# A change to a kernel

A Trainium2 kernel in raw Bass. Each change is traced through the code before it is run; then its result is given, and at the end why.

## The inputs

From the reference program:

~~~python
kernel_name = 'mk_dlrm_tower_d1_rec_r8_782db6'
~~~

The reference program's inputs, by name, type and shape:

~~~text
dense_ctx: float32 [2048, 16]
ids: int32 [2048, 32]
tbl_0: float32 [125000, 64]
tbl_1: float32 [1000, 64]
tbl_2: float32 [1000, 64]
tbl_3: float32 [1250, 64]
tbl_4: float32 [12500, 64]
tbl_5: float32 [1000, 64]
tbl_6: float32 [1250, 64]
tbl_7: float32 [12500, 64]
tbl_8: float32 [1250, 64]
tbl_9: float32 [1000, 64]
tbl_10: float32 [12500, 64]
tbl_11: float32 [1250, 64]
tbl_12: float32 [125000, 64]
tbl_13: float32 [125000, 64]
tbl_14: float32 [12500, 64]
tbl_15: float32 [12500, 64]
tbl_16: float32 [1000, 64]
tbl_17: float32 [12500, 64]
tbl_18: float32 [1000, 64]
tbl_19: float32 [1250, 64]
tbl_20: float32 [1000, 64]
tbl_21: float32 [12500, 64]
tbl_22: float32 [12500, 64]
tbl_23: float32 [1250, 64]
tbl_24: float32 [1000, 64]
tbl_25: float32 [1250, 64]
tbl_26: float32 [1000, 64]
tbl_27: float32 [1000, 64]
tbl_28: float32 [1000, 64]
tbl_29: float32 [1250, 64]
tbl_30: float32 [1000, 64]
tbl_31: float32 [1250, 64]
W_top1: float32 [544, 512]
b_top1: float32 [512]
W_top2: float32 [512, 256]
b_top2: float32 [256]
W_top3: float32 [256, 1]
L0_rec_kernels: float32 [496, 64, 64]
~~~

## The kernel

This version passes the check below.

~~~python
from contextlib import ExitStack
import concourse.bass as bass
from concourse import mybir
B, F, D = 2048, 32, 64
DENSE, H1, H2 = 16, 512, 256
P = 128
NQ = 8
QB = B // NQ
TILES = QB // P
STAGES = F // 2
GATHERS = 2 * TILES
GR = STAGES
XR = 2 * STAGES
IN_FLIGHT = 4
PR = 8
BR = 3
MR = 3
COLS = 4
def pair_index(i, j):
    return i * F - i * (i + 1) // 2 + j - i - 1
TURNED = [(1, 0), (1, 1), (1, 2), (2, 0), (2, 1), (2, 2), (3, 10), (3, 11)]
NT = len(TURNED) * TILES
EVEN = []
_rest = []
for _a in range(STAGES):
    for _m in range(_a):
        if (_a // COLS, _m) not in TURNED:
            _rest.append((_a, _a, _m, _m))
        if len(_rest) == 2:
            EVEN.append(sorted(_rest, key=lambda e: e[2]))
            _rest = []
    if _a % COLS == COLS - 1:
        EVEN.append([(_b - 1, _b, _b - 1, _b) for _b in (_a - 2, _a)])
NE = len(EVEN)
GROUP = 4
NG = NE // GROUP
NS = NE + NT
FIRST = [min(s for s, e in enumerate(EVEN) if any(a in d for d in e)) for a in range(STAGES)]
TURNED_AFTER = [8 + 49 * _i // 20 for _i in range(NT)]
STEPS = []
for _s in range(NE):
    STEPS.append(("even", _s))
    STEPS += [("turned", _i) for _i, _at in enumerate(TURNED_AFTER) if _at == _s]
STEP_OF = {e: s for s, e in enumerate(STEPS)}
K_AT = {}
_n = 0
for _what, _i in STEPS:
    if _what == "even":
        K_AT[_what, _i] = _n
        _n += 2
    elif _i % TILES == 0:
        K_AT[_what, _i // TILES] = _n
        _n += COLS
NK = _n
LAST_TURNED = {c: max(STEP_OF["turned", i] for i in range(NT) if TURNED[i // TILES][0] == c) for c, _ in TURNED}
QUADS_OF_BLOCK = 16
GROUPS_OF_BLOCK = QUADS_OF_BLOCK // GROUP
NB = NG // GROUPS_OF_BLOCK
ZTURNED, ZSHORT = NB, NB + 1
NZ = NB + 2
SUM_ROWS = F
ZLAST = SUM_ROWS + DENSE
K_LOADS = [4, 4, 8] + [16] * 7
K_OF = [n for n, size in enumerate(K_LOADS) for _ in range(size)]
STAGES_AT_ONCE = [1] + [2] * (NQ - 1)
STAGE_AHEAD_OF = [38, 42, 46, NE + 2, NE + 6, NE + 10, NE + 18, NE + 26]
AHEAD, BEHIND = {}, {}
for _a in range(STAGES):
    AHEAD.setdefault((0, max(0, FIRST[_a] - 1)), []).append(("x", 0, _a))
for _q in range(1, NQ):
    for _g, _e in ((1, ("t", 0)), (2, ("h1", 0)), (3, ("h1", 1)), (4, ("h1", 2)), (5, ("h1", 3)),
                   (7, ("h2", 0)), (8, ("h2", 1)), (10, ("y", 0))):
        BEHIND[_q, GROUP * _g + GROUP - 1] = [(_e[0], _q - 1, _e[1])]
    for _a in range(0, STAGES, 2):
        AHEAD.setdefault(divmod(NE * (_q - 1) + STAGE_AHEAD_OF[_a // 2], NE), []).append(("x", _q, _a))
ORDER = [e for q in range(NQ) for s in range(NE) for e in AHEAD.get((q, s), []) + BEHIND.get((q, s), [])] + [("t", NQ - 1, 0)]
PLACE = {e: n for n, e in enumerate(ORDER)}
SUM_BEHIND = (2, 3)
KEEP_Z = {GROUP * (GROUPS_OF_BLOCK * b + 1) - 1: b - 1 for b in range(1, NB)}
KEEP_LAST_Z = GROUP - 1
def dlrm_tower(nc, ids, tables, kmat, dense_t, w1, b1, w2, b2, w3, out):
    fp32, i32 = mybir.dt.float32, mybir.dt.int32
    ALU = mybir.AluOpType
    ACT = mybir.ActivationFunctionType
    AX = mybir.AxisListType
    ctx = ExitStack()
    with ctx:
        def sb(name, shape, dt=fp32):
            return ctx.enter_context(nc.sbuf_tensor(name, shape, dt))
        def pb(name, shape, dt=fp32):
            return ctx.enter_context(nc.psum_tensor(name, shape, dt))
        def sem(name):
            return ctx.enter_context(nc.semaphore(name))
        k_sb = sb("k_sb", [P, NK, P])
        x_t = sb("x_t", [P, XR, QB])
        gathered = sb("gathered", [P, TILES, GR, 2 * D])
        x_half = sb("x_half", [P, 2, D // 2])
        x_fold = sb("x_fold", [P, GR, TILES, 2, D // 4])
        prod = sb("prod", [P, PR, 2, 2 * QB])
        turned = sb("turned", [P, BR, 2, COLS * P])
        z_turned = sb("z_turned", [P, TILES, P])
        z_sb = sb("z_sb", [P, 2, NZ, QB])
        z_nat = sb("z_nat", [P, 2, TILES, SUM_ROWS])
        w1_sb = sb("w1_sb", [P, NZ, H1])
        w2_sb = sb("w2_sb", [P, H1 // P, H2])
        h1_sb = sb("h1_sb", [P, H1 // P, QB])
        h2_sb = sb("h2_sb", [P, H2 // P, QB])
        y_sb = sb("y_sb", [1, QB])
        idx = sb("idx", [P, NQ * STAGES * GATHERS], i32)
        ident = sb("ident", [P, P])
        sel = sb("sel", [P, 62])
        b1_sb = sb("b1_sb", [P, H1 // P])
        b2_sb = sb("b2_sb", [P, H2 // P])
        w3_sb = sb("w3_sb", [P, H2 // P])
        m_ps = pb("m_ps", [P, MR, 2, 512])
        acc = pb("acc", [P, 512])
        tr = pb("tr", [P, 2, 256])
        zeroed = sem("zeroed")
        consts_ready = sem("consts_ready")
        sel_zeroed = sem("sel_zeroed")
        z_zeroed = sem("z_zeroed")
        idx_loaded = sem("idx_loaded")
        k_loaded = [sem(f"k_loaded{n}") for n in range(len(K_LOADS))]
        small_loaded = sem("small_loaded")
        weights_loaded = sem("weights_loaded")
        dense_loaded = [sem(f"dense_loaded{r}") for r in range(2)]
        gather_landed = [sem(f"gather_landed{r}") for r in range(IN_FLIGHT)]
        tr_filled = sem("tr_filled")
        tr_kept = sem("tr_kept")
        step_done = sem("step_done")
        prod_ready = sem("prod_ready")
        reduced = sem("reduced")
        x_halved = sem("x_halved")
        x_folded = sem("x_folded")
        x_summed = sem("x_summed")
        turned_summed = sem("turned_summed")
        z_kept = sem("z_kept")
        h1_summed = sem("h1_summed")
        h1_ready = sem("h1_ready")
        h2_summed = sem("h2_summed")
        h2_ready = sem("h2_ready")
        y_summed = sem("y_summed")
        y_ready = sem("y_ready")
        y_stored = sem("y_stored")
        LAST = NQ - 1
        def place(what, q, n):
            return PLACE[what, q, n] + 1
        def place_of_stage(q, a):
            return place("x", q, a - a % STAGES_AT_ONCE[q])
        def slot(q, a):
            return (q * STAGES + a) % XR
        block = ctx.enter_context(nc.Block())
        @block.gpsimd
        def _(pool):
            nc.gpsimd.memset(ident[:], 0.0).then_inc(zeroed, 1)
            pool.wait_ge(zeroed, 1)
            nc.gpsimd.affine_select(out=ident[:], in_=ident[:], compare_op=ALU.not_equal, fill=1.0,
                                    base=0, pattern=[[-1, P]], channel_multiplier=1).then_inc(consts_ready, 1)
            pool.wait_ge(idx_loaded, 16)
            def halve(k):
                G, n = divmod(k, GATHERS)
                t, f = divmod(n, 2)
                at = gathered[:, t, G % GR, f * D:(f + 1) * D]
                pool.wait_ge(gather_landed[k % IN_FLIGHT], (k // IN_FLIGHT + 1) * 16)
                if k > 1:
                    pool.wait_ge(x_folded, k - 1)
                nc.gpsimd.tensor_tensor(x_half[:, k % 2, :], at[:, 0:D // 2], at[:, D // 2:D], ALU.add).then_inc(x_halved, 1)
            def fold(k):
                G, n = divmod(k, GATHERS)
                t, f = divmod(n, 2)
                pool.wait_ge(x_halved, k + 1)
                if n == 0 and G >= GR:
                    pool.wait_ge(x_summed, G - GR + 1)
                nc.gpsimd.tensor_tensor(x_fold[:, G % GR, t, f, :], x_half[:, k % 2, 0:D // 4],
                                        x_half[:, k % 2, D // 4:D // 2], ALU.add).then_inc(x_folded, 1)
            for k in range(NQ * STAGES * GATHERS):
                G, n = divmod(k, GATHERS)
                q, a = divmod(G, STAGES)
                t, f = divmod(n, 2)
                if k >= IN_FLIGHT:
                    halve(k - IN_FLIGHT)
                if k > IN_FLIGHT:
                    fold(k - IN_FLIGHT - 1)
                if n == 0 and G >= GR:
                    pool.wait_ge(tr_filled, place_of_stage(q - 1, a))
                    pool.wait_ge(x_halved, (G - GR + 1) * GATHERS)
                    if a // COLS in LAST_TURNED:
                        pool.wait_ge(prod_ready, (q - 1) * NS + LAST_TURNED[a // COLS] + 1)
                nc.gpsimd.indirect_dma_start(
                    out=gathered[:, t, G % GR, f * D:(f + 1) * D], out_offset=None, in_=tables[2 * (STAGES - 1 - a) + f],
                    in_offset=bass.IndirectOffsetOnAxis(ap=idx[:, k:k + 1], axis=0),
                ).then_inc(gather_landed[k % IN_FLIGHT], 16)
            for k in range(NQ * STAGES * GATHERS - IN_FLIGHT, NQ * STAGES * GATHERS):
                halve(k)
                fold(k - 1)
            fold(NQ * STAGES * GATHERS - 1)
        @block.sync
        def _(sp):
            sp.dma_start(idx[:], ids).then_inc(idx_loaded, 16)
            at = 0
            for n, size in enumerate(K_LOADS):
                sp.dma_start(k_sb[:, at:at + size, :], kmat[:, at * P:(at + size) * P].rearrange("p (d n) -> p d n", n=P)).then_inc(k_loaded[n], 16)
                at += size
            sp.dma_start(b1_sb[:], b1).then_inc(small_loaded, 16)
            sp.dma_start(b2_sb[:], b2).then_inc(small_loaded, 16)
            sp.dma_start(w3_sb[:], w3).then_inc(small_loaded, 16)
            sp.dma_start(w1_sb[:], w1.rearrange("(k p) n -> p k n", p=P)).then_inc(weights_loaded, 16)
            sp.dma_start(w2_sb[:], w2.rearrange("(k p) n -> p k n", p=P)).then_inc(weights_loaded, 16)
            sp.wait_ge(z_zeroed, 1)
            for q in range(NQ):
                if q >= 2:
                    sp.wait_ge(tr_kept, place("h1", q - 2, H1 // P - 1))
                sp.dma_start(z_sb[SUM_ROWS:ZLAST, q % 2, ZSHORT, :], dense_t[:, q * QB:(q + 1) * QB]).then_inc(dense_loaded[q % 2], 16)
                if q:
                    sp.wait_ge(tr_kept, place("y", q - 1, 0))
                    sp.dma_start(out[:, (q - 1) * QB:q * QB], y_sb[:]).then_inc(y_stored, 16)
            sp.wait_ge(y_ready, 1)
            sp.dma_start(out[:, LAST * QB:NQ * QB], y_sb[:]).then_inc(y_stored, 16)
            sp.wait_ge(y_stored, 16 * NQ)
        @block.scalar
        def _(act):
            def keep_x(q, a):
                act.wait_ge(tr_filled, place("x", q, a))
                n = STAGES_AT_ONCE[q]
                if q >= 2:
                    act.wait_ge(prod_ready, (q - 1) * NS)
                nc.scalar.activation(x_t[:, slot(q, a):slot(q, a) + n, :], tr[:, 0:n, :], ACT.Copy).then_inc(tr_kept, 1)
            def keep_h1(q, n):
                act.wait_ge(tr_filled, place("h1", q, n))
                nc.scalar.activation(h1_sb[:, n, :], tr[:, 0, :], ACT.Relu, bias=b1_sb[:, n:n + 1]).then_inc(tr_kept, 1)
            def keep_h2(q, n):
                act.wait_ge(tr_filled, place("h2", q, n))
                nc.scalar.activation(h2_sb[:, n, :], tr[:, 0, :], ACT.Relu, bias=b2_sb[:, n:n + 1]).then_inc(tr_kept, 1)
            def keep_y(q):
                act.wait_ge(tr_filled, place("y", q, 0))
                if q:
                    act.wait_ge(y_stored, 16 * q)
                nc.scalar.activation(y_sb[:], tr[0:1, 0, :], ACT.Copy).then_inc(tr_kept, 1)
            def keep_sums(q):
                act.wait_ge(tr_filled, place("t", q, 0))
                nc.scalar.activation(z_sb[:, q % 2, ZTURNED, :], tr[:, 0, :], ACT.Copy)
                nc.scalar.activation(z_sb[0:SUM_ROWS, q % 2, ZSHORT, :], tr[0:SUM_ROWS, 1, :], ACT.Copy).then_inc(tr_kept, 1)
            def keep(what, q, n):
                if what == "x":
                    keep_x(q, n)
                elif what == "t":
                    keep_sums(q)
                elif what == "h1":
                    keep_h1(q, n)
                elif what == "h2":
                    keep_h2(q, n)
                else:
                    keep_y(q)
            def keep_z(q, b):
                act.wait_ge(reduced, (q * NE + QUADS_OF_BLOCK * (b + 1)) // 2)
                nc.scalar.activation(z_sb[:, q % 2, b, :], acc[:, 0:QB], ACT.Copy).then_inc(z_kept, 1)
            def sum_turned(q, i, f):
                c, t = divmod(i, TILES)
                act.wait_ge(prod_ready, q * NS + STEP_OF["turned", i] + 1)
                for u in range(2 * COLS):
                    n = 2 * COLS * f + u
                    row = turned[:, (q * NT + i) % BR, f, u * D:(u + 1) * D]
                    last = nc.scalar.activation(row, row, ACT.Copy, accum_out=z_turned[:, t, 16 * c + n:16 * c + n + 1])
                last.then_inc(turned_summed, 1)
            def sums_due(step):
                for f in (1, 0):
                    q, at = divmod(step - SUM_BEHIND[f], NS)
                    if 0 <= q < NQ and STEPS[at][0] == "turned":
                        sum_turned(q, STEPS[at][1], f)
            act.wait_ge(small_loaded, 48)
            for q in range(NQ):
                for s, (kind, n) in enumerate(STEPS):
                    if kind == "even":
                        for what in AHEAD.get((q, n), ()):
                            keep(*what)
                        if n in KEEP_Z:
                            keep_z(q, KEEP_Z[n])
                        if q and n == KEEP_LAST_Z:
                            keep_z(q - 1, NB - 1)
                        for what in BEHIND.get((q, n), ()):
                            keep(*what)
                    sums_due(q * NS + s)
            for step in range(NQ * NS, NQ * NS + max(SUM_BEHIND)):
                sums_due(step)
            keep_z(LAST, NB - 1)
            keep_sums(LAST)
            for n in range(H1 // P):
                act.wait_ge(h1_summed, n + 1)
                nc.scalar.activation(h1_sb[:, n, :], m_ps[:, n // 2, n % 2, 0:QB], ACT.Relu,
                                     bias=b1_sb[:, n:n + 1]).then_inc(h1_ready, 1)
            for n in range(H2 // P):
                act.wait_ge(h2_summed, n + 1)
                nc.scalar.activation(h2_sb[:, n, :], m_ps[:, 2, n, 0:QB], ACT.Relu,
                                     bias=b2_sb[:, n:n + 1]).then_inc(h2_ready, 1)
            act.wait_ge(y_summed, 1)
            act.wait_ge(y_stored, 16 * LAST)
            nc.scalar.activation(y_sb[:], tr[0:1, 0, :], ACT.Copy).then_inc(y_ready, 1)
        @block.vector
        def _(dve):
            nc.vector.memset(sel[:], 0.0).then_inc(sel_zeroed, 1)
            dve.wait_ge(sel_zeroed, 1)
            nc.vector.memset(sel[0:D, 30:31], 1.0).then_inc(consts_ready, 1)
            nc.vector.memset(sel[D:P, 31:32], 1.0).then_inc(consts_ready, 1)
            nc.vector.memset(z_sb[:, :, ZSHORT, :], 0.0).then_inc(z_zeroed, 1)
            def sum_x(q, a):
                G = q * STAGES + a
                dve.wait_ge(x_folded, (G + 1) * GATHERS)
                if q >= 2 and a == 0:
                    dve.wait_ge(tr_filled, place("t", q - 2, 0))
                nc.vector.tensor_reduce(z_nat[:, q % 2, :, 2 * a:2 * a + 2], x_fold[:, G % GR, :, :, :],
                                        axis=AX.X, op=ALU.add).then_inc(x_summed, 1)
            def product(q, e):
                p, r, (one, two) = q * NS + STEP_OF["even", e], q * NE + e, EVEN[e]
                dve.wait_ge(step_done, p + 1)
                if r >= PR:
                    dve.wait_ge(reduced, (r - PR) // 2 + 1)
                m, n = slot(q, one[2]), slot(q, two[2])
                if one[2] != one[3]:
                    other = x_t[:, m:m + 4, :].rearrange("p (e u) n -> p u e n", u=2)
                elif m == n:
                    other = x_t[:, m, :].unsqueeze(1).unsqueeze(1).to_broadcast([P, 2, 2, QB])
                else:
                    other = x_t[:, m:n + 1:n - m, :].unsqueeze(1).to_broadcast([P, 2, 2, QB])
                nc.vector.tensor_tensor(prod[:, r % PR, :, :].rearrange("p u (e n) -> p u e n", e=2),
                                        m_ps[:, p % MR, :, :].rearrange("p u (e n) -> p u e n", e=2),
                                        other, ALU.mult).then_inc(prod_ready, 1)
            def turned_product(q, i):
                c, t = divmod(i, TILES)
                p, r, first = q * NS + STEP_OF["turned", i], q * NT + i, COLS * TURNED[c][0]
                if t == 0:
                    for landed in gather_landed:
                        dve.wait_ge(landed, (q * STAGES + first + COLS) * GATHERS // IN_FLIGHT * 16)
                dve.wait_ge(step_done, p + 1)
                if r >= BR:
                    dve.wait_ge(turned_summed, 2 * (r - BR + 1))
                at = (q * STAGES + first) % GR
                other = gathered[:, t, at:at + COLS, :].rearrange("p c n -> p (c n)").unsqueeze(1).to_broadcast([P, 2, COLS * P])
                nc.vector.tensor_tensor(turned[:, r % BR, :, :], m_ps[:, p % MR, :, :], other, ALU.mult).then_inc(prod_ready, 1)
            for q in range(NQ):
                for kind, n in STEPS:
                    if kind == "turned":
                        turned_product(q, n)
                        continue
                    for what, h, a in AHEAD.get((q, n), ()):
                        if what == "x":
                            for b in range(a, a + STAGES_AT_ONCE[h]):
                                sum_x(h, b)
                    product(q, n)
        @block.tensor
        def _(pe):
            pe.wait_ge(consts_ready, 3)
            def free_tr(what, q, n):
                if PLACE[what, q, n]:
                    pe.wait_ge(tr_kept, PLACE[what, q, n])
            def transpose(q, a):
                G, n = q * STAGES + a, STAGES_AT_ONCE[q]
                for landed in gather_landed:
                    pe.wait_ge(landed, (G + n) * GATHERS // IN_FLIGHT * 16)
                free_tr("x", q, a)
                for c in range(n):
                    for t in range(TILES):
                        last = nc.tensor.transpose(tr[:, c, t * P:(t + 1) * P], gathered[:, t, (G + c) % GR, :], ident[:])
                last.then_inc(tr_filled, 1)
            def sums(q):
                pe.wait_ge(turned_summed, 2 * (q + 1) * NT)
                pe.wait_ge(x_summed, (q + 1) * STAGES)
                for t in range(TILES):
                    nc.tensor.transpose(tr[:, 0, t * P:(t + 1) * P], z_turned[:, t, :], ident[:])
                for t in range(TILES):
                    last = nc.tensor.transpose(tr[0:SUM_ROWS, 1, t * P:(t + 1) * P], z_nat[:, q % 2, t, :], ident[:])
                last.then_inc(tr_filled, 1)
            def layer1(q, n, to, blocks, begin, end):
                for b in blocks:
                    last = nc.tensor.matmul(to, w1_sb[:, b, n * P:(n + 1) * P], z_sb[:, q % 2, b, :],
                                            start=(begin and b == blocks[0]), stop=(end and b == blocks[-1]))
                return last
            def layer2(n, to):
                for c in range(H1 // P):
                    last = nc.tensor.matmul(to, w2_sb[:, c, n * P:(n + 1) * P], h1_sb[:, c, :],
                                            start=(c == 0), stop=(c == H1 // P - 1))
                return last
            def layer3(to):
                for c in range(H2 // P):
                    last = nc.tensor.matmul(to, w3_sb[:, c:c + 1], h2_sb[:, c, :],
                                            start=(c == 0), stop=(c == H2 // P - 1))
                return last
            def fill(what, q, n):
                if what == "x":
                    transpose(q, n)
                    return
                free_tr(what, q, n)
                if what == "t":
                    sums(q)
                elif what == "h1":
                    if n == 0:
                        pe.wait_ge(weights_loaded, 32)
                        pe.wait_ge(z_kept, (q + 1) * NB)
                        pe.wait_ge(dense_loaded[q % 2], 16 * (q // 2 + 1))
                    layer1(q, n, tr[:, 0, :], range(NZ), True, True).then_inc(tr_filled, 1)
                elif what == "h2":
                    pe.wait_ge(tr_kept, place("h1", q, H1 // P - 1))
                    layer2(n, tr[:, 0, :]).then_inc(tr_filled, 1)
                else:
                    pe.wait_ge(tr_kept, place("h2", q, H2 // P - 1))
                    layer3(tr[0:1, 0, :]).then_inc(tr_filled, 1)
            def multiply(q, e):
                p, at = q * NS + STEP_OF["even", e], K_AT["even", e]
                if q == 0:
                    pe.wait_ge(k_loaded[K_OF[at]], 16)
                for a in range(STAGES):
                    if FIRST[a] == e and (a == STAGES - 1 or FIRST[a + 1] != e):
                        pe.wait_ge(tr_kept, place_of_stage(q, a))
                if p >= MR:
                    pe.wait_ge(prod_ready, p - MR + 1)
                for n, (a0, a1, _, _) in enumerate(EVEN[e]):
                    nc.tensor.matmul(m_ps[:, p % MR, 0, n * QB:(n + 1) * QB], k_sb[0:D, at + n, :], x_t[0:D, slot(q, a0), :],
                                     start=True, stop=True)
                    last = nc.tensor.matmul(m_ps[:, p % MR, 1, n * QB:(n + 1) * QB], k_sb[D:P, at + n, :], x_t[D:P, slot(q, a1), :],
                                            start=True, stop=True)
                last.then_inc(step_done, 1)
            def multiply_turned(q, i):
                c, t = divmod(i, TILES)
                p, at, m = q * NS + STEP_OF["turned", i], K_AT["turned", c], TURNED[c][1]
                if q == 0 and t == 0:
                    pe.wait_ge(k_loaded[K_OF[at]], 16)
                    pe.wait_ge(k_loaded[K_OF[at + COLS - 1]], 16)
                if t == 0:
                    pe.wait_ge(tr_kept, place_of_stage(q, m))
                pe.wait_ge(prod_ready, p - MR + 1)
                for f in range(2):
                    last = nc.tensor.matmul(m_ps[:, p % MR, f, :], x_t[f * D:(f + 1) * D, slot(q, m), t * P:(t + 1) * P],
                                            k_sb[f * D:(f + 1) * D, at:at + COLS, :].rearrange("p c n -> p (c n)"),
                                            start=True, stop=True)
                last.then_inc(step_done, 1)
            def reduce(q, g):
                if g % GROUPS_OF_BLOCK == 0 and (q or g):
                    pe.wait_ge(z_kept, q * NB + g // GROUPS_OF_BLOCK)
                for e in range(GROUP * g, GROUP * (g + 1)):
                    row = e % QUADS_OF_BLOCK
                    pe.wait_ge(prod_ready, q * NS + STEP_OF["even", e] + 1)
                    for c in range(4):
                        n, u = divmod(c, 2)
                        last = nc.tensor.matmul(acc[c * 32:c * 32 + 32, 0:QB], sel[:, 30 - 2 * row:62 - 2 * row],
                                                prod[:, (q * NE + e) % PR, u, n * QB:(n + 1) * QB],
                                                start=(row == 0), stop=(row == QUADS_OF_BLOCK - 1))
                    if e % 2:
                        last.then_inc(reduced, 1)
            for q in range(NQ):
                for kind, n in STEPS:
                    if kind == "turned":
                        multiply_turned(q, n)
                        continue
                    for what in AHEAD.get((q, n), ()):
                        fill(*what)
                    multiply(q, n)
                    if n % GROUP == GROUP - 1:
                        if n >= GROUP:
                            reduce(q, n // GROUP - 1)
                        elif q:
                            reduce(q - 1, NG - 1)
                    for what in BEHIND.get((q, n), ()):
                        fill(*what)
            reduce(LAST, NG - 1)
            fill("t", LAST, 0)
            pe.wait_ge(dense_loaded[LAST % 2], 16 * (LAST // 2 + 1))
            pe.wait_ge(z_kept, NQ * NB - 1)
            pe.wait_ge(prod_ready, NQ * NS)
            for n in range(H1 // P):
                layer1(LAST, n, m_ps[:, n // 2, n % 2, 0:QB], range(NB - 1), True, False)
            pe.wait_ge(tr_kept, place("t", LAST, 0))
            pe.wait_ge(z_kept, NQ * NB)
            for n in range(H1 // P):
                layer1(LAST, n, m_ps[:, n // 2, n % 2, 0:QB], (NB - 1, ZTURNED, ZSHORT), False, True).then_inc(h1_summed, 1)
            pe.wait_ge(h1_ready, H1 // P)
            for n in range(H2 // P):
                layer2(n, m_ps[:, 2, n, 0:QB]).then_inc(h2_summed, 1)
            pe.wait_ge(h2_ready, H2 // P)
            pe.wait_ge(tr_kept, len(ORDER))
            layer3(tr[0:1, 0, :]).then_inc(y_summed, 1)
def kernel(**inputs):
    import numpy as np
    import concourse.bacc as bacc
    from concourse.bass_utils import run_bass_kernel_spmd
    ids = np.asarray(inputs["ids"])
    k_in = np.asarray(inputs["L0_rec_kernels"])
    w1_in = np.asarray(inputs["W_top1"])
    ids_l = ids.reshape(NQ, TILES, P, STAGES, 2)[:, :, :, ::-1, :].transpose(2, 0, 3, 1, 4)
    k_l = np.zeros((P, NK, P), k_in.dtype)
    w1_l = np.zeros((NZ, P, H1), w1_in.dtype)
    def pair(i, j):
        p = pair_index(min(i, j), max(i, j))
        return (k_in[p] if i < j else k_in[p].T), w1_in[F + p]
    for e, doubles in enumerate(EVEN):
        b, row = divmod(e, QUADS_OF_BLOCK)
        for n, (a0, a1, u0, u1) in enumerate(doubles):
            for half, (a, u) in enumerate(((a0, u0), (a1, u1))):
                i = 2 * (STAGES - 1 - a) + half
                for t in range(2):
                    j = 2 * (STAGES - 1 - u) + t
                    if i == j or (u0 != u1 and t == half):
                        continue
                    k_l[half * D:half * D + D, K_AT["even", e] + n, t * D:t * D + D], w1_l[b, 32 * (2 * n + half) + 2 * row + t] = pair(i, j)
    for c, (block, m) in enumerate(TURNED):
        for half in range(2):
            i = 2 * (STAGES - 1 - m) + half
            for n in range(2 * COLS):
                a, t = COLS * block + n // 2, n % 2
                j = 2 * (STAGES - 1 - a) + t
                k_l[half * D:half * D + D, K_AT["turned", c] + n // 2, t * D:t * D + D], w1_l[ZTURNED, 16 * c + 8 * half + n] = pair(i, j)
    for f in range(F):
        w1_l[ZSHORT, F - 2 - 2 * (f // 2) + f % 2] = w1_in[f]
    w1_l[ZSHORT, SUM_ROWS:ZLAST] = w1_in[w1_in.shape[0] - DENSE:]
    arrays = {
        "ids": np.ascontiguousarray(ids_l).reshape(P, NQ * STAGES * GATHERS),
        "kmat": k_l.reshape(P, NK * P),
        "dense_t": np.ascontiguousarray(np.asarray(inputs["dense_ctx"]).T),
        "w1": w1_l.reshape(NZ * P, H1),
        "b1": np.ascontiguousarray(np.asarray(inputs["b_top1"]).reshape(H1 // P, P).T),
        "w2": np.ascontiguousarray(inputs["W_top2"]),
        "b2": np.ascontiguousarray(np.asarray(inputs["b_top2"]).reshape(H2 // P, P).T),
        "w3": np.ascontiguousarray(np.asarray(inputs["W_top3"]).reshape(H2 // P, P).T),
    }
    for f in range(F):
        arrays[f"tbl_{f}"] = np.ascontiguousarray(inputs[f"tbl_{f}"])
    nc = bacc.Bacc("TRN2", target_bir_lowering=False, num_devices=1)
    aps = {name: nc.dram_tensor(f"in_{name}", a.shape, mybir.dt.from_np(a.dtype), kind="ExternalInput").ap()
           for name, a in arrays.items()}
    out = nc.dram_tensor("out_y", (1, B), mybir.dt.float32, kind="ExternalOutput").ap()
    dlrm_tower(nc, aps["ids"], [aps[f"tbl_{f}"] for f in range(F)], aps["kmat"], aps["dense_t"],
               aps["w1"], aps["b1"], aps["w2"], aps["b2"], aps["w3"], out)
    r = run_bass_kernel_spmd(nc, [{f"in_{n}": a for n, a in arrays.items()}], core_ids=[0])
    return np.asarray(r.results[0]["out_y"]).reshape(B, 1)
~~~

## The check

Each version is built for the chip and then run in the instruction-level simulator with its race detector on. The run must end, and the outputs must be finite and agree with the reference within bounds. A version can fail by a data race, a semaphore race, a deadlock, NaN or inf, wrong values, a read of memory that it has not written, or a refusal by the build. The simulator fills memory that was never written with NaN and refuses most reads of bytes that still belong to an earlier tile.

## Change 1, to the kernel above

~~~diff
--- before.py
+++ after.py
@@ -13,13 +13,18 @@
 XR = 2 * STAGES
 IN_FLIGHT = 4
 PR = 8
-BR = 3
+BA = 4
+BD = 1
 MR = 3
 COLS = 4
 def pair_index(i, j):
     return i * F - i * (i + 1) // 2 + j - i - 1
-TURNED = [(1, 0), (1, 1), (1, 2), (2, 0), (2, 1), (2, 2), (3, 10), (3, 11)]
+TURNED = [(1, _m) for _m in range(4)] + [(2, _m) for _m in range(6)] + [(3, _m) for _m in range(6)]
 NT = len(TURNED) * TILES
+BY_VECTOR = [_i % 8 in (1, 3, 5) for _i in range(NT)]
+RANK = [sum(v == BY_VECTOR[_i] for v in BY_VECTOR[:_i]) for _i in range(NT)]
+NTD = sum(BY_VECTOR)
+NTA = NT - NTD
 EVEN = []
 _rest = []
 for _a in range(STAGES):
@@ -36,15 +41,19 @@
 NG = NE // GROUP
 NS = NE + NT
 FIRST = [min(s for s, e in enumerate(EVEN) if any(a in d for d in e)) for a in range(STAGES)]
-TURNED_AFTER = [8 + 49 * _i // 20 for _i in range(NT)]
-STEPS = []
-for _s in range(NE):
-    STEPS.append(("even", _s))
-    STEPS += [("turned", _i) for _i, _at in enumerate(TURNED_AFTER) if _at == _s]
-STEP_OF = {e: s for s, e in enumerate(STEPS)}
+TURNED_FIRST = [7 + _i for _i in range(8)] + [15] * 4 + [16 + _i for _i in range(8)] + [27, 28, 29, 29, 30, 30] + [31] * 6
+TURNED_LATER = [GROUP * (1 + _i * 7 // NT) + GROUP - 1 for _i in range(NT)]
+def order_of(turned_after):
+    steps = []
+    for e in range(NE):
+        steps.append(("even", e))
+        steps += [("turned", i) for i, at in enumerate(turned_after) if at == e]
+    return steps
+STEPS = [order_of(TURNED_FIRST)] + [order_of(TURNED_LATER)] * (NQ - 1)
+STEP_OF = [{e: s for s, e in enumerate(steps)} for steps in STEPS]
 K_AT = {}
 _n = 0
-for _what, _i in STEPS:
+for _what, _i in STEPS[0]:
     if _what == "even":
         K_AT[_what, _i] = _n
         _n += 2
@@ -52,28 +61,34 @@
         K_AT[_what, _i // TILES] = _n
         _n += COLS
 NK = _n
-LAST_TURNED = {c: max(STEP_OF["turned", i] for i in range(NT) if TURNED[i // TILES][0] == c) for c, _ in TURNED}
+LAST_TURNED = [{c: max(at["turned", i] for i in range(NT) if TURNED[i // TILES][0] == c) for c, _ in TURNED} for at in STEP_OF]
 QUADS_OF_BLOCK = 16
 GROUPS_OF_BLOCK = QUADS_OF_BLOCK // GROUP
 NB = NG // GROUPS_OF_BLOCK
-ZTURNED, ZSHORT = NB, NB + 1
-NZ = NB + 2
+TURNED_OF_BLOCK = P // (4 * COLS)
+ZB = len(TURNED) // TURNED_OF_BLOCK
+ZTURNED, ZSHORT = NB, NB + ZB
+NZ = NB + ZB + 1
 SUM_ROWS = F
 ZLAST = SUM_ROWS + DENSE
 K_LOADS = [4, 4, 8] + [16] * 7
 K_OF = [n for n, size in enumerate(K_LOADS) for _ in range(size)]
 STAGES_AT_ONCE = [1] + [2] * (NQ - 1)
-STAGE_AHEAD_OF = [38, 42, 46, NE + 2, NE + 6, NE + 10, NE + 18, NE + 26]
+STAGE_AHEAD_OF = [26, 30, NE + 1, NE + 5, NE + 9, NE + 13, NE + 17, NE + 21]
 AHEAD, BEHIND = {}, {}
 for _a in range(STAGES):
     AHEAD.setdefault((0, max(0, FIRST[_a] - 1)), []).append(("x", 0, _a))
 for _q in range(1, NQ):
-    for _g, _e in ((1, ("t", 0)), (2, ("h1", 0)), (3, ("h1", 1)), (4, ("h1", 2)), (5, ("h1", 3)),
-                   (7, ("h2", 0)), (8, ("h2", 1)), (10, ("y", 0))):
+    AHEAD[_q, 7] = [("xsum", _q - 1, 0)]
+    AHEAD[_q, 11] = [("t", _q - 1, 0)]
+    for _g, _e in ((2, ("h1", 0)), (3, ("h1", 1)), (4, ("h1", 2)), (5, ("h1", 3)), (6, ("h2", 0)), (7, ("h2", 1))):
         BEHIND[_q, GROUP * _g + GROUP - 1] = [(_e[0], _q - 1, _e[1])]
+    if _q > 1:
+        BEHIND[_q, GROUP - 1] = [("y", _q - 2, 0)]
     for _a in range(0, STAGES, 2):
         AHEAD.setdefault(divmod(NE * (_q - 1) + STAGE_AHEAD_OF[_a // 2], NE), []).append(("x", _q, _a))
-ORDER = [e for q in range(NQ) for s in range(NE) for e in AHEAD.get((q, s), []) + BEHIND.get((q, s), [])] + [("t", NQ - 1, 0)]
+ORDER = [e for q in range(NQ) for s in range(NE) for e in AHEAD.get((q, s), []) + BEHIND.get((q, s), [])]
+ORDER += [("y", NQ - 2, 0), ("xsum", NQ - 1, 0), ("t", NQ - 1, 0)]
 PLACE = {e: n for n, e in enumerate(ORDER)}
 SUM_BEHIND = (2, 3)
 KEEP_Z = {GROUP * (GROUPS_OF_BLOCK * b + 1) - 1: b - 1 for b in range(1, NB)}
@@ -97,8 +112,9 @@
         x_half = sb("x_half", [P, 2, D // 2])
         x_fold = sb("x_fold", [P, GR, TILES, 2, D // 4])
         prod = sb("prod", [P, PR, 2, 2 * QB])
-        turned = sb("turned", [P, BR, 2, COLS * P])
-        z_turned = sb("z_turned", [P, TILES, P])
+        turned_act = sb("turned_act", [P, BA, 2, COLS * P])
+        turned_dve = sb("turned_dve", [P, BD, 2, COLS * P])
+        z_turned = sb("z_turned", [P, 2, TILES, ZB * P])
         z_sb = sb("z_sb", [P, 2, NZ, QB])
         z_nat = sb("z_nat", [P, 2, TILES, SUM_ROWS])
         w1_sb = sb("w1_sb", [P, NZ, H1])
@@ -133,7 +149,8 @@
         x_halved = sem("x_halved")
         x_folded = sem("x_folded")
         x_summed = sem("x_summed")
-        turned_summed = sem("turned_summed")
+        summed_act = sem("summed_act")
+        summed_dve = sem("summed_dve")
         z_kept = sem("z_kept")
         h1_summed = sem("h1_summed")
         h1_ready = sem("h1_ready")
@@ -184,8 +201,8 @@
                 if n == 0 and G >= GR:
                     pool.wait_ge(tr_filled, place_of_stage(q - 1, a))
                     pool.wait_ge(x_halved, (G - GR + 1) * GATHERS)
-                    if a // COLS in LAST_TURNED:
-                        pool.wait_ge(prod_ready, (q - 1) * NS + LAST_TURNED[a // COLS] + 1)
+                    if a // COLS in LAST_TURNED[q - 1]:
+                        pool.wait_ge(prod_ready, (q - 1) * NS + LAST_TURNED[q - 1][a // COLS] + 1)
                 nc.gpsimd.indirect_dma_start(
                     out=gathered[:, t, G % GR, f * D:(f + 1) * D], out_offset=None, in_=tables[2 * (STAGES - 1 - a) + f],
                     in_offset=bass.IndirectOffsetOnAxis(ap=idx[:, k:k + 1], axis=0),
@@ -197,13 +214,15 @@
         @block.sync
         def _(sp):
             sp.dma_start(idx[:], ids).then_inc(idx_loaded, 16)
-            at = 0
-            for n, size in enumerate(K_LOADS):
-                sp.dma_start(k_sb[:, at:at + size, :], kmat[:, at * P:(at + size) * P].rearrange("p (d n) -> p d n", n=P)).then_inc(k_loaded[n], 16)
-                at += size
             sp.dma_start(b1_sb[:], b1).then_inc(small_loaded, 16)
             sp.dma_start(b2_sb[:], b2).then_inc(small_loaded, 16)
             sp.dma_start(w3_sb[:], w3).then_inc(small_loaded, 16)
+            at = 0
+            for n, size in enumerate(K_LOADS):
+                if n > 2:
+                    sp.wait_ge(x_halved, 5 * (n - 2))
+                sp.dma_start(k_sb[:, at:at + size, :], kmat[:, at * P:(at + size) * P].rearrange("p (d n) -> p d n", n=P)).then_inc(k_loaded[n], 16)
+                at += size
             sp.dma_start(w1_sb[:], w1.rearrange("(k p) n -> p k n", p=P)).then_inc(weights_loaded, 16)
             sp.dma_start(w2_sb[:], w2.rearrange("(k p) n -> p k n", p=P)).then_inc(weights_loaded, 16)
             sp.wait_ge(z_zeroed, 1)
@@ -211,9 +230,11 @@
                 if q >= 2:
                     sp.wait_ge(tr_kept, place("h1", q - 2, H1 // P - 1))
                 sp.dma_start(z_sb[SUM_ROWS:ZLAST, q % 2, ZSHORT, :], dense_t[:, q * QB:(q + 1) * QB]).then_inc(dense_loaded[q % 2], 16)
-                if q:
-                    sp.wait_ge(tr_kept, place("y", q - 1, 0))
-                    sp.dma_start(out[:, (q - 1) * QB:q * QB], y_sb[:]).then_inc(y_stored, 16)
+                if q >= 2:
+                    sp.wait_ge(tr_kept, place("y", q - 2, 0))
+                    sp.dma_start(out[:, (q - 2) * QB:(q - 1) * QB], y_sb[:]).then_inc(y_stored, 16)
+            sp.wait_ge(tr_kept, place("y", LAST - 1, 0))
+            sp.dma_start(out[:, (LAST - 1) * QB:LAST * QB], y_sb[:]).then_inc(y_stored, 16)
             sp.wait_ge(y_ready, 1)
             sp.dma_start(out[:, LAST * QB:NQ * QB], y_sb[:]).then_inc(y_stored, 16)
             sp.wait_ge(y_stored, 16 * NQ)
@@ -236,15 +257,19 @@
                 if q:
                     act.wait_ge(y_stored, 16 * q)
                 nc.scalar.activation(y_sb[:], tr[0:1, 0, :], ACT.Copy).then_inc(tr_kept, 1)
-            def keep_sums(q):
+            def keep_sums_of_x(q):
+                act.wait_ge(tr_filled, place("xsum", q, 0))
+                nc.scalar.activation(z_sb[0:SUM_ROWS, q % 2, ZSHORT, :], tr[0:SUM_ROWS, 0, :], ACT.Copy).then_inc(tr_kept, 1)
+            def keep_turned(q):
                 act.wait_ge(tr_filled, place("t", q, 0))
-                nc.scalar.activation(z_sb[:, q % 2, ZTURNED, :], tr[:, 0, :], ACT.Copy)
-                nc.scalar.activation(z_sb[0:SUM_ROWS, q % 2, ZSHORT, :], tr[0:SUM_ROWS, 1, :], ACT.Copy).then_inc(tr_kept, 1)
+                nc.scalar.activation(z_sb[:, q % 2, ZTURNED:ZTURNED + ZB, :], tr[:, 0:ZB, :], ACT.Copy).then_inc(tr_kept, 1)
             def keep(what, q, n):
                 if what == "x":
                     keep_x(q, n)
+                elif what == "xsum":
+                    keep_sums_of_x(q)
                 elif what == "t":
-                    keep_sums(q)
+                    keep_turned(q)
                 elif what == "h1":
                     keep_h1(q, n)
                 elif what == "h2":
@@ -256,20 +281,21 @@
                 nc.scalar.activation(z_sb[:, q % 2, b, :], acc[:, 0:QB], ACT.Copy).then_inc(z_kept, 1)
             def sum_turned(q, i, f):
                 c, t = divmod(i, TILES)
-                act.wait_ge(prod_ready, q * NS + STEP_OF["turned", i] + 1)
+                act.wait_ge(prod_ready, q * NS + STEP_OF[q]["turned", i] + 1)
                 for u in range(2 * COLS):
                     n = 2 * COLS * f + u
-                    row = turned[:, (q * NT + i) % BR, f, u * D:(u + 1) * D]
-                    last = nc.scalar.activation(row, row, ACT.Copy, accum_out=z_turned[:, t, 16 * c + n:16 * c + n + 1])
-                last.then_inc(turned_summed, 1)
+                    row = turned_act[:, (q * NTA + RANK[i]) % BA, f, u * D:(u + 1) * D]
+                    last = nc.scalar.activation(row, row, ACT.Copy,
+                                                accum_out=z_turned[:, q % 2, t, 16 * c + n:16 * c + n + 1])
+                last.then_inc(summed_act, 1)
             def sums_due(step):
                 for f in (1, 0):
                     q, at = divmod(step - SUM_BEHIND[f], NS)
-                    if 0 <= q < NQ and STEPS[at][0] == "turned":
-                        sum_turned(q, STEPS[at][1], f)
+                    if 0 <= q < NQ and STEPS[q][at][0] == "turned" and not BY_VECTOR[STEPS[q][at][1]]:
+                        sum_turned(q, STEPS[q][at][1], f)
             act.wait_ge(small_loaded, 48)
             for q in range(NQ):
-                for s, (kind, n) in enumerate(STEPS):
+                for s, (kind, n) in enumerate(STEPS[q]):
                     if kind == "even":
                         for what in AHEAD.get((q, n), ()):
                             keep(*what)
@@ -282,8 +308,10 @@
                     sums_due(q * NS + s)
             for step in range(NQ * NS, NQ * NS + max(SUM_BEHIND)):
                 sums_due(step)
+            keep_y(LAST - 1)
             keep_z(LAST, NB - 1)
-            keep_sums(LAST)
+            keep_sums_of_x(LAST)
+            keep_turned(LAST)
             for n in range(H1 // P):
                 act.wait_ge(h1_summed, n + 1)
                 nc.scalar.activation(h1_sb[:, n, :], m_ps[:, n // 2, n % 2, 0:QB], ACT.Relu,
@@ -306,11 +334,11 @@
                 G = q * STAGES + a
                 dve.wait_ge(x_folded, (G + 1) * GATHERS)
                 if q >= 2 and a == 0:
-                    dve.wait_ge(tr_filled, place("t", q - 2, 0))
+                    dve.wait_ge(tr_filled, place("xsum", q - 2, 0))
                 nc.vector.tensor_reduce(z_nat[:, q % 2, :, 2 * a:2 * a + 2], x_fold[:, G % GR, :, :, :],
                                         axis=AX.X, op=ALU.add).then_inc(x_summed, 1)
             def product(q, e):
-                p, r, (one, two) = q * NS + STEP_OF["even", e], q * NE + e, EVEN[e]
+                p, r, (one, two) = q * NS + STEP_OF[q]["even", e], q * NE + e, EVEN[e]
                 dve.wait_ge(step_done, p + 1)
                 if r >= PR:
                     dve.wait_ge(reduced, (r - PR) // 2 + 1)
@@ -326,26 +354,51 @@
                                         other, ALU.mult).then_inc(prod_ready, 1)
             def turned_product(q, i):
                 c, t = divmod(i, TILES)
-                p, r, first = q * NS + STEP_OF["turned", i], q * NT + i, COLS * TURNED[c][0]
+                p, first = q * NS + STEP_OF[q]["turned", i], COLS * TURNED[c][0]
                 if t == 0:
                     for landed in gather_landed:
                         dve.wait_ge(landed, (q * STAGES + first + COLS) * GATHERS // IN_FLIGHT * 16)
                 dve.wait_ge(step_done, p + 1)
-                if r >= BR:
-                    dve.wait_ge(turned_summed, 2 * (r - BR + 1))
+                if BY_VECTOR[i]:
+                    r = q * NTD + RANK[i]
+                    to = turned_dve[:, r % BD, :, :]
+                    if r >= BD:
+                        dve.wait_ge(summed_dve, r - BD + 1)
+                else:
+                    r = q * NTA + RANK[i]
+                    to = turned_act[:, r % BA, :, :]
+                    if r >= BA:
+                        dve.wait_ge(summed_act, 2 * (r - BA + 1))
                 at = (q * STAGES + first) % GR
                 other = gathered[:, t, at:at + COLS, :].rearrange("p c n -> p (c n)").unsqueeze(1).to_broadcast([P, 2, COLS * P])
-                nc.vector.tensor_tensor(turned[:, r % BR, :, :], m_ps[:, p % MR, :, :], other, ALU.mult).then_inc(prod_ready, 1)
+                nc.vector.tensor_tensor(to, m_ps[:, p % MR, :, :], other, ALU.mult).then_inc(prod_ready, 1)
+            def sum_turned(q, i):
+                c, t = divmod(i, TILES)
+                dve.wait_ge(prod_ready, q * NS + STEP_OF[q]["turned", i] + 1)
+                if q >= 2:
+                    dve.wait_ge(tr_filled, place("t", q - 2, 0))
+                nc.vector.tensor_reduce(z_turned[:, q % 2, t, 16 * c:16 * c + 16],
+                                        turned_dve[:, (q * NTD + RANK[i]) % BD, :, :].rearrange("p f (u n) -> p f u n", n=D),
+                                        axis=AX.X, op=ALU.add).then_inc(summed_dve, 1)
+            waiting = []
             for q in range(NQ):
-                for kind, n in STEPS:
+                for s, (kind, n) in enumerate(STEPS[q]):
                     if kind == "turned":
+                        if BY_VECTOR[n] and len(waiting) == BD:
+                            sum_turned(*waiting.pop(0))
                         turned_product(q, n)
+                        if BY_VECTOR[n]:
+                            waiting.append((q, n))
                         continue
                     for what, h, a in AHEAD.get((q, n), ()):
                         if what == "x":
                             for b in range(a, a + STAGES_AT_ONCE[h]):
                                 sum_x(h, b)
                     product(q, n)
+                    if waiting and n % GROUP == GROUP - 1:
+                        sum_turned(*waiting.pop(0))
+            for one in waiting:
+                sum_turned(*one)
         @block.tensor
         def _(pe):
             pe.wait_ge(consts_ready, 3)
@@ -361,13 +414,17 @@
                     for t in range(TILES):
                         last = nc.tensor.transpose(tr[:, c, t * P:(t + 1) * P], gathered[:, t, (G + c) % GR, :], ident[:])
                 last.then_inc(tr_filled, 1)
-            def sums(q):
-                pe.wait_ge(turned_summed, 2 * (q + 1) * NT)
+            def sums_of_x(q):
                 pe.wait_ge(x_summed, (q + 1) * STAGES)
                 for t in range(TILES):
-                    nc.tensor.transpose(tr[:, 0, t * P:(t + 1) * P], z_turned[:, t, :], ident[:])
-                for t in range(TILES):
-                    last = nc.tensor.transpose(tr[0:SUM_ROWS, 1, t * P:(t + 1) * P], z_nat[:, q % 2, t, :], ident[:])
+                    last = nc.tensor.transpose(tr[0:SUM_ROWS, 0, t * P:(t + 1) * P], z_nat[:, q % 2, t, :], ident[:])
+                last.then_inc(tr_filled, 1)
+            def sums_of_turned(q):
+                pe.wait_ge(summed_act, 2 * (q + 1) * NTA)
+                pe.wait_ge(summed_dve, (q + 1) * NTD)
+                for b in range(ZB):
+                    for t in range(TILES):
+                        last = nc.tensor.transpose(tr[:, b, t * P:(t + 1) * P], z_turned[:, q % 2, t, b * P:(b + 1) * P], ident[:])
                 last.then_inc(tr_filled, 1)
             def layer1(q, n, to, blocks, begin, end):
                 for b in blocks:
@@ -389,8 +446,10 @@
                     transpose(q, n)
                     return
                 free_tr(what, q, n)
-                if what == "t":
-                    sums(q)
+                if what == "xsum":
+                    sums_of_x(q)
+                elif what == "t":
+                    sums_of_turned(q)
                 elif what == "h1":
                     if n == 0:
                         pe.wait_ge(weights_loaded, 32)
@@ -404,7 +463,7 @@
                     pe.wait_ge(tr_kept, place("h2", q, H2 // P - 1))
                     layer3(tr[0:1, 0, :]).then_inc(tr_filled, 1)
             def multiply(q, e):
-                p, at = q * NS + STEP_OF["even", e], K_AT["even", e]
+                p, at = q * NS + STEP_OF[q]["even", e], K_AT["even", e]
                 if q == 0:
                     pe.wait_ge(k_loaded[K_OF[at]], 16)
                 for a in range(STAGES):
@@ -420,7 +479,7 @@
                 last.then_inc(step_done, 1)
             def multiply_turned(q, i):
                 c, t = divmod(i, TILES)
-                p, at, m = q * NS + STEP_OF["turned", i], K_AT["turned", c], TURNED[c][1]
+                p, at, m = q * NS + STEP_OF[q]["turned", i], K_AT["turned", c], TURNED[c][1]
                 if q == 0 and t == 0:
                     pe.wait_ge(k_loaded[K_OF[at]], 16)
                     pe.wait_ge(k_loaded[K_OF[at + COLS - 1]], 16)
@@ -437,7 +496,7 @@
                     pe.wait_ge(z_kept, q * NB + g // GROUPS_OF_BLOCK)
                 for e in range(GROUP * g, GROUP * (g + 1)):
                     row = e % QUADS_OF_BLOCK
-                    pe.wait_ge(prod_ready, q * NS + STEP_OF["even", e] + 1)
+                    pe.wait_ge(prod_ready, q * NS + STEP_OF[q]["even", e] + 1)
                     for c in range(4):
                         n, u = divmod(c, 2)
                         last = nc.tensor.matmul(acc[c * 32:c * 32 + 32, 0:QB], sel[:, 30 - 2 * row:62 - 2 * row],
@@ -446,7 +505,7 @@
                     if e % 2:
                         last.then_inc(reduced, 1)
             for q in range(NQ):
-                for kind, n in STEPS:
+                for kind, n in STEPS[q]:
                     if kind == "turned":
                         multiply_turned(q, n)
                         continue
@@ -461,16 +520,18 @@
                     for what in BEHIND.get((q, n), ()):
                         fill(*what)
             reduce(LAST, NG - 1)
-            fill("t", LAST, 0)
+            fill("y", LAST - 1, 0)
+            fill("xsum", LAST, 0)
             pe.wait_ge(dense_loaded[LAST % 2], 16 * (LAST // 2 + 1))
             pe.wait_ge(z_kept, NQ * NB - 1)
             pe.wait_ge(prod_ready, NQ * NS)
             for n in range(H1 // P):
                 layer1(LAST, n, m_ps[:, n // 2, n % 2, 0:QB], range(NB - 1), True, False)
+            fill("t", LAST, 0)
             pe.wait_ge(tr_kept, place("t", LAST, 0))
             pe.wait_ge(z_kept, NQ * NB)
             for n in range(H1 // P):
-                layer1(LAST, n, m_ps[:, n // 2, n % 2, 0:QB], (NB - 1, ZTURNED, ZSHORT), False, True).then_inc(h1_summed, 1)
+                layer1(LAST, n, m_ps[:, n // 2, n % 2, 0:QB], range(NB - 1, NZ), False, True).then_inc(h1_summed, 1)
             pe.wait_ge(h1_ready, H1 // P)
             for n in range(H2 // P):
                 layer2(n, m_ps[:, 2, n, 0:QB]).then_inc(h2_summed, 1)
@@ -506,7 +567,7 @@
             for n in range(2 * COLS):
                 a, t = COLS * block + n // 2, n % 2
                 j = 2 * (STAGES - 1 - a) + t
-                k_l[half * D:half * D + D, K_AT["turned", c] + n // 2, t * D:t * D + D], w1_l[ZTURNED, 16 * c + 8 * half + n] = pair(i, j)
+                k_l[half * D:half * D + D, K_AT["turned", c] + n // 2, t * D:t * D + D], w1_l[ZTURNED + c // TURNED_OF_BLOCK, 16 * (c % TURNED_OF_BLOCK) + 8 * half + n] = pair(i, j)
     for f in range(F):
         w1_l[ZSHORT, F - 2 - 2 * (f // 2) + f % 2] = w1_in[f]
     w1_l[ZSHORT, SUM_ROWS:ZLAST] = w1_in[w1_in.shape[0] - DENSE:]
~~~

### Trace

1. The hunks in order:
 - Constants: `BR` becomes `BA = 4`, `BD = 1`. `TURNED` grows from 8 to 16 entries. `BY_VECTOR`, `RANK`, `NTD` and `NTA` are new.
 - `STEPS`, `STEP_OF` and `LAST_TURNED` become per-q lists, with one order for q = 0 and another for later q.
 - `ZB`, `NZ` and `ZSHORT` move, `STAGE_AHEAD_OF` gets new numbers, and "xsum" and "y" get new places in `ORDER`.
 - Buffers: `turned_act`, `turned_dve`, and a two-parity `z_turned`. Semaphores: `summed_act`, `summed_dve`.
 - Pool: the `LAST_TURNED[q - 1]` index. SP: K loads paced by `x_halved`, output stores one batch later.
 - ACT: `keep_sums` is split and only non-vector turned steps are summed. DVE: its own `sum_turned` and a `waiting` list.
 - PE: `sums` is split, the tail is reordered, and the host layout of `w1_l` follows.

2. Counts. Pairs with m < a number 120. The turned pairs are 4·4 + 4·6 + 4·6 = 64, leaving 56, or 28 even steps, plus 4 diagonal steps. So NE = 32, NG = 8, NB = 2, NT = 32, NS = 64. NK = 2·32 + 4·16 = 128, and `K_LOADS` sums to 16 + 112 = 128. `TURNED_FIRST` has 8+4+8+6+6 = 32 entries. ZB = 16 // 8 = 2, and NZ = 5. The counts agree.

3. Does SBUF still hold everything? In bytes per partition:
 - k_sb 65536, x_t 32768, gathered 16384, x_half 256, x_fold 4096, prod 32768: 151808.
 - turned_act 16384, turned_dve 4096, z_turned 4096, z_sb 10240, z_nat 512: running total 187136.
 - w1 10240, w2 4096, h1 4096, h2 2048, y 1024, idx 2048, ident 512, sel 248, and 32 for the small ones: 211480.
 The Trainium skill's SBUF page gives about 208 KiB usable, which is 212992. It fits with about 1,300 bytes left. PSUM is unchanged.

4. The even list by hand.
 - Stages 1 to 3 give six pairs: e0 = (1,0),(2,0); e1 = (3,0),(2,1); e2 = (3,1),(3,2). e3 is the diagonal of 0..3.
 - Stage 4 has m = 0..3, all turned, so it adds nothing. Stage 5 keeps only (5,4), and stage 6 keeps (6,4),(6,5). Hence e4 = [(5,5,4,4),(6,6,4,4)].
 - e5 = (7,4),(6,5); e6 = (7,5),(7,6); e7 is the diagonal.
 - Stage 8 keeps m = 6, 7, which is e8. e9 = (9,6),(9,7); e10 = (10,6),(9,8); stage 11 first appears in e12.
 - Stage 12 starts at e16, 13 at e19, 14 at e22 and 15 at e26.
 So `FIRST` = 0,0,0,1,4,4,4,5,8,9,10,12,16,19,22,26.

5. The q = 0 fills. Each goes at `max(0, FIRST[_a] - 1)`: stages 0..3 at e0, stages 4, 5 and 6 at e3, stage 7 at e4, stage 15 at e25. Every one precedes its first use. The list adapts to `FIRST`, so nothing hangs there.

6. The K loads now wait `sp.wait_ge(x_halved, 5 * (n - 2))`. The last, n = 9, needs 35 halves. Batch 0 alone issues 64 gathers with no wait on PE, and `halve` waits only for gathers and folds on its own queue. No cycle arises. The small loads moved earlier need nothing.

7. Turned slots. With BA = 4, `dve.wait_ge(summed_act, 2 * (r - BA + 1))` at r = 4 asks for 2, both halves of rank 0. ACT sums those two and three steps behind, so DVE can proceed. With BD = 1, `if BY_VECTOR[n] and len(waiting) == BD: sum_turned(...)` runs before the next vector-owned product, so r = 1 finds `summed_dve` at 1. DVE waits on its own earlier increment, which closes that.

8. `z_turned` by parity. For q = 2 ACT writes parity 0 after its own `keep_turned(0)`, which waited `tr_filled` at place "t",0; DVE has an explicit wait on that place. The PE read of batch 0 is therefore complete before either rewrite.

9. The fills for q ≥ 1 come from fixed numbers: `STAGE_AHEAD_OF = [26, 30, NE + 1, NE + 5, NE + 9, NE + 13, NE + 17, NE + 21]`, placed by `divmod(NE * (_q - 1) + STAGE_AHEAD_OF[_a // 2], NE)`. For q = 1: stages 0-1 at (0,26), 2-3 at (0,30), 4-5 at (1,1), 6-7 at (1,5), 8-9 at (1,9), 10-11 at (1,13), 12-13 at (1,17), 14-15 at (1,21). Do these precede `FIRST`? Stages 4-5 at 1 against 4: yes. Stages 6-7 at 5 against FIRST[6] = 4: no.

10. Follow that on PE. `multiply(1, 4)` loops over a with `FIRST[a] == e and (a == STAGES - 1 or FIRST[a + 1] != e)`. FIRST[6] = 4 and FIRST[7] = 5, so a = 6 is selected and the line is `pe.wait_ge(tr_kept, place_of_stage(q, a))` for ("x",1,6). In `ORDER` the 16 batch-0 stages take 0..15, ("x",1,0) takes 16, ("x",1,2) 17, ("x",1,4) 18 and ("x",1,6) 19. The wait needs `tr_kept` ≥ 20.

11. Can `tr_kept` reach 20? Each entry of `ORDER` is kept once by ACT, after `act.wait_ge(tr_filled, place("x", q, a))`. The 20th keep needs `tr_filled` = 20, which comes from `transpose(1, 6)`. PE issues that in the AHEAD loop of n = 5, after `multiply(1, 4)` on the same queue. `BEHIND` has nothing for batch 1 before e11, and the "y" entry at GROUP - 1 exists only for `_q > 1`. So `tr_filled` stops at 19, `tr_kept` stops at 19, and PE waits for ever.

12. Was the old table sound by the same test? Old `TURNED` left (4,3),(5,3) in e4, and (5,4),(6,3) in e5, so FIRST[6] was 5, while the fill was at NE + 2, step 2. So the old numbers respected the need. The new ones break it again at stage 8 (fill 9, first use 8), stage 10 (13 against 10) and stage 12 (17 against 16).

13. Is there an earlier stop or a refusal? The new DVE reduce reads a 4-D SBUF view and writes 16 columns in the same order as f, u. The new ACT copy reads `tr[:, 0:ZB, :]`, 512 fp32 in one bank, into two contiguous z blocks. Both are legal for their engines. Batch 0 shows no unordered pair in the changed lines.

14. Weighing. The self-wait of PE at q = 1, e = 4 depends on no timing and is met on every schedule. The other changed accesses examined are ordered by semaphores. The forecast is a hang, with PE stuck at `tr_kept` ≥ 20 and DVE, ACT and Pool stalling behind it.

Verdict before the run: it deadlocks (chance of passing: 3 in 100).

### Result

The version deadlocked.

~~~text
DeadlockException: Deadlock detected!
simulate(): machine quiescent with 18 timeline(s) still parked — deadlock:
  Core 0: ACT waits for PE, PE waits for ACT.
  Core 0: ACT is stuck at I-5035 (Activation, kernel.py:248): tr_filled (Sem123) is 19 and must be >= 20. PE I-11138 (Matmult, kernel.py:415) would add 1, but comes 10 instructions after I-11125, where PE is stuck; 117 more instructions would add to it.
  Core 0: PE is stuck at I-11125 (EventSemaphore, just before kernel.py:475): tr_kept (Sem124) is 19 and must be >= 20. ACT I-5035 (Activation, kernel.py:248) would add 1, but ACT is stuck at it; 117 more instructions would add to it.
  Core 0: DVE is stuck at I-8218 (Ev
~~~

## Trying a fix

Steps 9 to 11 found this fault: PE's `tr_kept` 19 against 20 is the wait for ("x",1,6), and ACT's `tr_filled` 19 against 20 is its keep. Step 12's later breaches, stages 8, 10 and 12, need earlier fills too. The message is cut at DVE.

~~~diff
--- before.py
+++ after.py
@@ -75,5 +75,5 @@
 K_OF = [n for n, size in enumerate(K_LOADS) for _ in range(size)]
 STAGES_AT_ONCE = [1] + [2] * (NQ - 1)
-STAGE_AHEAD_OF = [26, 30, NE + 1, NE + 5, NE + 9, NE + 13, NE + 17, NE + 21]
+STAGE_AHEAD_OF = [26, 30, NE + 1, NE + 3, NE + 6, NE + 9, NE + 13, NE + 21]
 AHEAD, BEHIND = {}, {}
 for _a in range(STAGES):
~~~

Stages 6, 8, 10, 12 and 14 now fill at 3, 6, 9, 13 and 21, before first uses 4, 8, 10, 16 and 22. Earlier fills need earlier gathers: the sum of stage 11 needs Pool past stage 12's gate, hence the previous batch's last turned product, which precedes step 0. `PLACE` follows the table and no buffer grows. The tail and later batches are still unrun, a modest risk. Chance of passing: 88 in 100.

The patched version passed the check.

The run confirms that with four fills moved earlier every batch completes and the outputs agree; it was not run on a chip. The patch cures the fault, since each fill now comes before its first use, and it keeps the rest of the change. It gives up the later placing of stages 6, 8, 10 and 12. No run tested those four moves singly. `STAGE_AHEAD_OF` is still written by hand, while batch 0's fills follow `FIRST`.

## Why change 1 failed

The deciding rule comes from the code: PE runs one queue in order, so a fill must be issued before the multiply that waits for its keep. Before the change nothing but the hand-chosen numbers of `STAGE_AHEAD_OF` kept that order for batches after the first; step 12 checks this for stage 6.

A chip would hang too (not run): each queue waits on the other, and the Trainium skill's page on debugging hangs lists unsatisfiable semaphore waits as a cause.

The trace in hindsight. The forecast of a deadlock was right, and steps 9 to 11 decided it.

The late fills of stages 8, 10 and 12 in step 12 never came into play, because the run stopped first. The patched version has none of them, and its pass also bears out steps 7 and 8 for the batches that the failing run did not reach. The printed part of the message does not name Pool; by the code Pool stalls too, as step 14 says, at its gate for stage 4 of batch 2, which needs a turned product of batch 1.

To carry over. When a change alters which steps a derived schedule contains, or moves a hand-written fill position, recompute each stage's first use and compare it with every such position, since a wait that needs a fill issued after it on the same queue can never be met.
